# A change to a kernel

A Trainium2 kernel in Tile for eight cores. Each change is traced through the code before it is run; then its result is given, and at the end why.

## The kernel

This version passes the check below.

~~~python
import numpy as np
import ml_dtypes
from concourse import bass, mybir
from concourse.libnrt import get_dma_mask_from_physical, logical_to_physical_core_id, CoreAddress
F32 = mybir.dt.float32
BF = mybir.dt.bfloat16
U32 = mybir.dt.uint32
ACT = mybir.ActivationFunctionType
OP = mybir.AluOpType
AX = mybir.AxisListType
NCH = 16
CT = 98
KS = 24
NE = 8
D = 128
TOK = NCH * CT
CAP = 1024
ITERS = 2
KP = 32
PAY = 26
GROUPS = [list(range(8))]
def input_shard_spec():
    return {"x": (("core_a", "core_b", "hbm"), None, None, None)}
def _const_table():
    p = np.arange(128)
    cols = {}
    cols["ident"] = np.eye(128)
    cols["mean"] = np.full((128, 128), 1.0 / 128)
    cols["g8"] = (p[:, None] % 8 == p[None, :] % 8)
    chunk = 4 * (p // 8 % 4) + p // 32
    cols["s16"] = (chunk[:, None] == np.arange(16)[None, :])
    cols["me"] = (p[:, None] % 8 == np.arange(8)[None, :])
    cols["mc4"] = (chunk[:, None] % 4 == np.arange(4)[None, :])
    sel = np.zeros((128, 4, 8))
    sel[p, chunk // 4, p % 8] = 1
    cols["selge"] = sel.reshape(128, 32)
    cols["cent"] = np.eye(128) - 1.0 / 128
    cols["mc16"] = (p[:, None] // 8 == np.arange(16)[None, :])
    cols["io98"] = np.tile(np.arange(98.0)[None, :], (128, 1))
    off, at = {}, 0
    for k, v in cols.items():
        off[k] = (at, at + v.shape[1])
        at += v.shape[1]
    arr = np.concatenate([np.asarray(v, np.float32) for v in cols.values()], 1)
    return arr.astype(ml_dtypes.bfloat16), off
def _const32():
    p = np.arange(128)
    cols = {}
    cols["iop"] = p[:, None].astype(np.float32)
    frac = np.array([0.25, 0.5, 0.75, 1.0, 0.0])
    lo, wd = np.array([-0.3, 1.3]), np.array([1.9, -1.9])
    cols["ta"] = np.tile(lo[0] + wd[0] * frac, (128, 1))
    cols["tb"] = np.tile(lo[1] + wd[1] * frac, (128, 1))
    cols["sa"] = np.tile(1.9 * np.array([4.0, 1.0, 2.0, 3.0]) / 16, (128, 1))
    cols["ident"] = np.eye(128)
    cols["g8"] = (p[:, None] % 8 == p[None, :] % 8)
    cols["g8m"] = (p[:, None] % 8 == p[None, :] % 8) / 128.0
    cols["mc16"] = (p[:, None] // 8 == np.arange(16)[None, :])
    cols["io32"] = np.tile(np.arange(32.0)[None, :], (128, 1))
    off, at = {}, 0
    for k, v in cols.items():
        off[k] = (at, at + v.shape[1])
        at += v.shape[1]
    return np.concatenate([np.asarray(v, np.float32) for v in cols.values()], 1), off
def kernel(tc, ins, outs):
    nc = tc.nc
    E = mybir.EngineType
    with tc.sbuf_pool(name="cst", bufs=1) as cst, tc.sbuf_pool(name="wk", bufs=1) as wk, \
            tc.sbuf_pool(name="rot", bufs=4) as rot, tc.psum_pool(name="ps", bufs=2) as ps:
        with tc.manual_schedule(engines={E.PE, E.DVE, E.Activation, E.Pool}):
            _body(tc, nc, ins, outs[0], cst, wk, rot, ps)
def _body(tc, nc, ins, out, cst, wk, rot, ps):
    PE, DV, AC, PO = nc.tensor, nc.vector, nc.scalar, nc.gpsimd
    x_d = ins["x"]
    cb_np, cbo = _const_table()
    cf_np, cfo = _const32()
    cb_d = nc.inline_tensor(cb_np, name="cb_table")
    cf_d = nc.inline_tensor(cf_np, name="cf_table")
    def bo():
        return ps.tile([128, 512], F32, name="o", bufs=3)
    def bh():
        return ps.tile([128, 512], F32, name="h", bufs=3)
    def by():
        return ps.tile([128, 512], F32, name="y", bufs=2)
    x_sb = wk.tile([128, 2, 784], BF, name="x_sb")
    cb = cst.tile([128, cb_np.shape[1]], BF, name="cb")
    cf = cst.tile([128, cf_np.shape[1]], F32, name="cf")
    dw = cst.tile([128, 9], BF, name="dw")
    prow = cst.tile([10, 128], BF, name="prow")
    pw = cst.tile([128, 128], BF, name="pw")
    wr = cst.tile([128, 8], BF, name="wr")
    b2r = cst.tile([128, 128], BF, name="b2r")
    w1 = cst.tile([128, NE, 512], BF, name="w1")
    w1l = cst.tile([128, NE, 512], BF, name="w1l")
    w1p = cst.tile([128, NE, 512], BF, name="w1p")
    w2 = cst.tile([128, NE, 4, 128], BF, name="w2")
    names = ["bn1_v", "bn2_v", "bn1_g", "bn2_g", "dw_b", "bn1_m", "bn1_b", "pw_b", "bn2_m", "bn2_b"]
    def row(eng, n):
        i = names.index(n)
        eng.dma_start(out=prow[i:i + 1, :], in_=ins["L0_conv_" + n][:].unsqueeze(0))
    nc.sync.dma_start(out=x_sb[:, 0, :], in_=x_d[0].rearrange("c h w -> c (h w)"))
    AC.dma_start(out=cb[:], in_=cb_d[:])
    PO.dma_start(out=dw[:], in_=ins["L0_conv_dw_w"][:].rearrange("c o h w -> c (o h w)"))
    nc.sync.dma_start(out=x_sb[:, 1, :], in_=x_d[1].rearrange("c h w -> c (h w)"))
    row(AC, "bn1_v")
    row(AC, "bn2_v")
    AC.preload_act_table_set("natural_log_exp_and_others")
    row(PO, "bn2_g")
    row(PO, "pw_b")
    row(PO, "bn2_m")
    for n in ["bn1_g", "dw_b", "bn1_m", "bn1_b", "bn2_b"]:
        row(nc.sync, n)
    PO.dma_start(out=pw[:], in_=ins["L0_conv_pw_w"][:].rearrange("o i h w -> o (i h w)"))
    PO.dma_start(out=wr[:], in_=ins["L0_ffn_Wr"][:])
    nc.sync.dma_start(out=cf[:], in_=cf_d[:])
    nc.sync.dma_start(out=w1[:], in_=ins["L0_ffn_W1"][:].rearrange("e d f -> d e f"))
    nc.sync.dma_start(out=w1l[0:127, :, :],
                      in_=ins["L0_ffn_W1"][:, 127, :].unsqueeze(0).to_broadcast([127, NE, 512]))
    nc.sync.dma_start(out=w1p[127:128, :, :], in_=ins["L0_ffn_b1"][:].unsqueeze(0))
    nc.sync.dma_start(out=w2[:], in_=ins["L0_ffn_W2"][:].rearrange("e (p t) d -> p e t d", t=4))
    PO.dma_start(out=b2r[:], in_=ins["L0_ffn_b2"][:].unsqueeze(0).to_broadcast([16, 8, 128]))
    def CB(k):
        return cb[:, cbo[k][0]:cbo[k][1]]
    def CF(k):
        return cf[:, cfo[k][0]:cfo[k][1]]
    wsrc = cst.tile([128, 512], BF, name="wsrc")
    DV.memset(wsrc[:], 0.0)
    eps = cst.tile([128, 4], F32, name="eps")
    DV.memset(eps[:, 0:1], 1e-6)
    DV.memset(eps[:, 1:2], 1e-5)
    DV.memset(eps[:, 2:3], float(np.float32(np.e)))
    wcf = cst.tile([128, 8], F32, name="wcf")
    wcb = cst.tile([128, 16], BF, name="wcb")
    xpad = wk.tile([128, 2, 30, 30], BF, name="xpad")
    DV.memset(xpad[:], 0.0)
    hT = [wk.tile([128, 4, 8, KP], BF, name="hT%d" % i) for i in range(3)]
    for t in hT:
        DV.memset(t[:], 0.0)
    xT = wk.tile([CT, NCH, D], BF, name="xT")
    PO.memset(xT[:, :, 127:128], 1.0)
    idxf = wk.tile([128, KP], BF, name="idxf")
    wVp = wk.tile([128, KP], BF, name="wVp")
    PO.memset(idxf[:], -1.0)
    PO.memset(wVp[:], 0.0)
    pay = wk.tile([128, PAY], F32, name="pay")
    PO.memset(pay[:, 24:26], 0.0)
    sel = cst.tile([128, NCH, CT], BF, name="sel")
    PO.tensor_copy(sel[:], CB("s16").unsqueeze(2).to_broadcast([128, NCH, CT]))
    b2c = cst.tile([128, NCH, D], BF, name="b2c")
    def w1sub(e):
        PO.tensor_tensor(w1p[0:127, e, :], w1[0:127, e, :], w1l[0:127, e, :], OP.subtract)
    prm = cst.tile([128, 10], F32, name="prm")
    P_ = {n: prm[:, i:i + 1] for i, n in enumerate(names)}
    sc = cst.tile([128, 8], F32, name="sc")
    bias1, bias2 = sc[:, 0:1], sc[:, 1:2]
    inv = sc[:, 6:8]
    inv1, inv2 = sc[:, 6:7], sc[:, 7:8]
    diag = cst.tile([128, 9, 128], BF, name="diag")
    pws = cst.tile([128, 128], BF, name="pws")
    pwt = cst.tile([128, 128], BF, name="pwt")
    h1 = wk.tile([128, 2, 784], BF, name="h1")
    am = wk.tile([128, 8], F32, name="am")
    pwm = wk.tile([128, 2, 128], BF, name="pwm")
    h2 = wk.tile([128, 2, 784], F32, name="h2")
    xcs, sqs, vps, rss, cps, pps = {}, {}, {}, {}, {}, {}
    def hs(i):
        return slice(392 * i, 392 * i + 392)
    warm = bh()
    for _ in range(7):
        PE.matmul(warm[:, 0:512], lhsT=wsrc[:, 0:128], rhs=wsrc[:], start=True, stop=True)
    def cen(i):
        xcs[i] = bo() if i < 3 else by()
        PE.matmul(xcs[i][:, 0:392], lhsT=CB("cent"), rhs=x_sb[:, i // 2, hs(i % 2)], start=True, stop=True)
    def sq(i):
        sqs[i] = rot.tile([128, 392], BF, name="sq")
        AC.activation(sqs[i][:], xcs[i][:, 0:392], ACT.Square)
    def var(i):
        vps[i] = bh()
        PE.matmul(vps[i][:, 0:392], lhsT=CB("mean"), rhs=sqs[i][:], start=True, stop=True)
    def ln(i):
        rss[i] = rot.tile([128, 392], F32, name="rs")
        AC.activation(rss[i][:], vps[i][:, 0:392], ACT.Ln, bias=eps[:, 0:1])
    def ex(i):
        AC.activation(rss[i][:], rss[i][:], ACT.Exp, scale=-0.5)
    def xhat(i):
        b, hh = divmod(i, 2)
        DV.tensor_tensor(xpad[:, b, 1 + 14 * hh:15 + 14 * hh, 1:29],
                         xcs[i][:, 0:392].rearrange("p (h w) -> p h w", w=28),
                         rss[i][:].rearrange("p (h w) -> p h w", w=28), OP.mult)
    def conv(i, t0=0, t1=9):
        b, hh = divmod(i, 2)
        if t0 == 0:
            cps[i] = bo()
        for t in range(t0, t1):
            dy, dx = divmod(t, 3)
            PE.matmul(cps[i][:, 0:392].rearrange("p (h w) -> p h w", w=28), lhsT=diag[:, t, :],
                      rhs=xpad[:, b, 14 * hh + dy:14 * hh + dy + 14, dx:dx + 28], start=t == 0, stop=t == 8)
    def h1e(i):
        b, hh = divmod(i, 2)
        AC.activation(h1[:, b, hs(hh)], cps[i][:, 0:392], ACT.Relu, bias=bias1, scale=inv1)
    def max1(i):
        b, hh = divmod(i, 2)
        jk = rot.tile([128, 392], BF, name="jk1")
        DV.tensor_scalar(jk[:], h1[:, b, hs(hh)], 1.0, am[:, i - 1:i] if hh else 0.0, OP.mult, OP.max,
                         accum_out=am[:, i:i + 1])
    def mask1(b):
        DV.scalar_tensor_tensor(pwm[:, b, :], am[:, 2 * b + 1:2 * b + 2].to_broadcast([128, 128]), 4.0, pwt[:],
                                OP.is_ge, OP.mult)
    def pwc(b):
        for hh in range(2):
            i = 2 * b + hh
            pps[i] = bh()
            PE.matmul(pps[i][:, 0:392], lhsT=pwm[:, b, :], rhs=h1[:, b, hs(hh)], start=True, stop=True)
    def h2e(i):
        AC.activation(h2[:, i // 2, hs(i % 2)], pps[i][:, 0:392], ACT.Relu, bias=bias2)
    h2h = wk.tile([128, TOK], BF, name="h2h")
    def max2(i):
        b, hh = divmod(i, 2)
        jk = rot.tile([128, 392], BF, name="jk1")
        DV.tensor_scalar(jk[:], h2h[:, hs(i)] if b else h2[:, b, hs(hh)], 1.0, am[:, 3 + i:4 + i] if hh else 0.0, OP.mult, OP.max,
                         accum_out=am[:, 4 + i:5 + i])
    cm = wk.tile([128, 2, 128], BF, name="cm")
    wcm = wk.tile([128, 2, 16], BF, name="wcm")
    dm = wk.tile([128, 2, 128], BF, name="dm")
    def mk_(dst, src, b):
        DV.scalar_tensor_tensor(dst, am[:, 5 + 2 * b:6 + 2 * b].to_broadcast(list(dst.shape)), 0.001, src,
                                OP.is_ge, OP.mult)
    def maskw(b):
        mk_(cm[:, b, :], CB("cent"), b)
        mk_(wcm[:, b, :], wcb[:], b)
    mkc = wk.tile([128, 2], F32, name="mkc")
    def maskd(b):
        DV.tensor_scalar(mkc[:, b:b + 1], am[:, 5 + 2 * b:6 + 2 * b], 0.001, None, OP.is_ge)
        mk_(dm[:, b, :], CB("ident"), b)
    t32 = wk.tile([128, 4, 2, CT], F32, name="t32")
    def resid(q):
        b, hh = divmod(q, 2)
        sl = slice(392 * hh, 392 * hh + 196)
        DV.scalar_tensor_tensor(t32[:, q, :, :].rearrange("p c j -> p (c j)"), h2[:, b, sl], mkc[:, b:b + 1],
                                x_sb[:, b, sl], OP.mult, OP.add)
    def dummy(tile, n, w=512):
        for _ in range(n):
            PE.matmul(tile[:, 0:w], lhsT=wsrc[:, 0:128], rhs=wsrc[:, 0:w], start=True, stop=True)
    h2l = wk.tile([128, TOK], BF, name="h2l")
    ssq = wk.tile([CT, NCH], F32, name="ssq")
    rstd = wk.tile([CT, NCH], F32, name="rstd")
    LT = wk.tile([CT, NCH, 8], F32, name="LT")
    LP = wk.tile([CT, 4, 4, 8], F32, name="LP")
    xf = x_sb[:].rearrange("p b s -> p (b s)")
    cts = {}
    tk = {}
    def hi_(eng, i):
        if eng is AC:
            AC.activation(h2h[:, hs(i)], pps[i][:, 0:392], ACT.Relu, bias=bias2)
        else:
            eng.tensor_copy(h2h[:, hs(i)], h2[:, i // 2, hs(i % 2)])
    def lo_(eng, i):
        eng.tensor_tensor(h2l[:, hs(i)], h2[:, i // 2, hs(i % 2)], h2h[:, hs(i)], OP.subtract)
    def tok_mm(q, part):
        if part == 0:
            cts[q] = bo() if q < 3 else bh()
        src = (xf, h2h, h2l)[part]
        cen_, wca = (CB("cent"), wcb) if part == 0 else (cm[:, q // 2, :], wcm[:, q // 2, :])
        for k in range(4):
            c = 4 * q + k
            sl = slice(CT * c, CT * c + CT)
            n = 8 if part == 2 else 16
            lo8 = tk["ps"][0:CT, 16 * c:16 * c + n]
            PE.matmul(cts[q][0:CT, 128 * k:128 * k + 128], lhsT=src[:, sl], rhs=cen_,
                      start=part == 0 and k == 0, stop=part == 2 and k == 3)
            if part == 0 and q < 2 or part == 1 and q >= 2:
                PE.matmul(lo8, lhsT=xf[:, sl], rhs=wcb[:], start=c % 8 == 0, stop=False)
            if part:
                PE.matmul(lo8, lhsT=src[:, sl], rhs=wca[:, 0:n], start=False, stop=part == 2 and c % 8 == 7)
    s2 = {}
    def sqa(q, acc):
        s2[q] = rot.tile([CT, 512], F32, name="s2")
        if acc:
            for k in range(4):
                AC.activation(s2[q][:, 128 * k:128 * k + 128], cts[q][0:CT, 128 * k:128 * k + 128], ACT.Square,
                              accum_out=ssq[:, 4 * q + k:4 * q + k + 1])
        else:
            AC.activation(s2[q][:], cts[q][0:CT, :], ACT.Square)
    def red(q):
        DV.tensor_reduce(ssq[:, 4 * q:4 * q + 4], s2[q][:].rearrange("p (k d) -> p k d", d=D), AX.X, OP.add)
    def rst(b):
        bs = slice(8 * b, 8 * b + 8)
        AC.activation(rstd[:, bs], ssq[:, bs], ACT.Ln, bias=eps[0:CT, 1:2], scale=1.0 / D)
        AC.activation(rstd[:, bs], rstd[:, bs], ACT.Exp, scale=-0.5)
    def ltn():
        tv = tk["ps"][0:CT, 0:256].rearrange("p (c h e) -> p c h e", h=2, e=8)
        DV.tensor_reduce(LT[:], tv.rearrange("p c h e -> p c e h"), AX.X, OP.add)
    def ltm():
        DV.tensor_tensor(LP[:].rearrange("p r q e -> p q r e"), LT[:].rearrange("p (q r) e -> p q r e", r=4),
                         rstd[:].rearrange("p (q r) -> p q r", r=4).unsqueeze(3).to_broadcast([CT, 4, 4, 8]),
                         OP.mult)
    def xte(q, ks=range(4)):
        for k in ks:
            c = 4 * q + k
            AC.activation(xT[:, c, 0:127], cts[q][0:CT, 128 * k:128 * k + 127], ACT.Copy, scale=rstd[:, c:c + 1])
    def xted(q, ks=range(4)):
        for k in ks:
            c = 4 * q + k
            DV.tensor_scalar(xT[:, c, 0:127], cts[q][0:CT, 128 * k:128 * k + 127], rstd[:, c:c + 1], None, OP.mult)
    for t in range(9):
        DV.tensor_scalar(diag[:, t, :], CB("ident"), dw[:, t:t + 1], None, OP.mult)
    cen(0)
    cen(1)
    cen(2)
    cen(3)
    sq(0)
    sq(1)
    sq(2)
    sq(3)
    var(0)
    var(1)
    pp = by()
    PE.matmul(pp[:, 0:10], lhsT=prow[:], rhs=CB("ident")[0:10, 0:10], start=True, stop=True)
    PE.matmul(pp[:, 16:24], lhsT=CB("mean"), rhs=wr[:], start=True, stop=True)
    DV.tensor_copy(prm[:], pp[:, 0:10])
    tl = rot.tile([128, 2], F32, name="tl")
    ln(0)
    ex(0)
    var(2)
    var(3)
    ln(1)
    ex(1)
    AC.activation(tl[:], prm[:, 0:2], ACT.Ln, bias=eps[:, 1:2])
    AC.activation(tl[:], tl[:], ACT.Exp, scale=-0.5)
    xhat(0)
    xhat(1)
    DV.tensor_mul(inv, tl[:], prm[:, 2:4])
    DV.tensor_scalar(pws[:], pw[:], inv2, None, OP.mult)
    DV.tensor_sub(sc[:, 4:5], P_["dw_b"], P_["bn1_m"])
    DV.tensor_sub(sc[:, 5:6], P_["pw_b"], P_["bn2_m"])
    for _ in range(6):
        PE.matmul(pp[:, 256:512], lhsT=wsrc[:, 0:128], rhs=wsrc[:, 0:256], start=True, stop=True)
    cps[0] = bo()
    for t in range(3):
        PE.matmul(cps[0][:, 0:392].rearrange("p (h w) -> p h w", w=28), lhsT=diag[:, t, :],
                  rhs=xpad[:, 0, 0:14, t:t + 28], start=t == 0, stop=False)
    conv(0, 3)
    PE.matmul(pp[:, 128:256], lhsT=pws[:], rhs=CB("ident"), start=True, stop=True)
    DV.scalar_tensor_tensor(bias1, sc[:, 4:5], inv1, P_["bn1_b"], OP.mult, OP.add)
    DV.scalar_tensor_tensor(bias2, sc[:, 5:6], inv2, P_["bn2_b"], OP.mult, OP.add)
    DV.tensor_copy(pwt[:], pp[:, 128:256])
    DV.tensor_sub(wcf[:], wr[:], pp[:, 16:24])
    DV.tensor_copy(wcb[:, 0:8], wcf[:])
    DV.tensor_sub(wcb[:, 8:16], wcf[:], wcb[:, 0:8])
    ln(2)
    ln(3)
    ex(2)
    ex(3)
    xhat(2)
    xhat(3)
    h1e(0)
    conv(1)
    max1(0)
    h1e(1)
    max1(1)
    mask1(0)
    conv(2)
    pwc(0)
    conv(3)
    h1e(2)
    max1(2)
    h2e(0)
    max2(0)
    h2e(1)
    max2(1)
    maskw(0)
    h1e(3)
    max1(3)
    mask1(1)
    PO.tensor_tensor(b2c[:], b2r[:].unsqueeze(1).to_broadcast([128, NCH, D]),
                     CB("s16").unsqueeze(2).to_broadcast([128, NCH, D]), OP.mult)
    w1sub(0)
    w1sub(1)
    hi_(PO, 0)
    lo_(PO, 0)
    hi_(PO, 1)
    lo_(PO, 1)
    w1sub(2)
    tk["ps"] = by()
    tok_mm(0, 0)
    tok_mm(1, 0)
    tok_mm(2, 0)
    pwc(1)
    hi_(AC, 2)
    hi_(AC, 3)
    h2e(2)
    h2e(3)
    max2(2)
    tok_mm(3, 0)
    tok_mm(0, 1)
    tok_mm(1, 1)
    tok_mm(0, 2)
    tok_mm(1, 2)
    max2(3)
    maskw(1)
    lo_(DV, 2)
    lo_(PO, 3)
    w1sub(3)
    w1sub(4)
    w1sub(5)
    w1sub(6)
    w1sub(7)
    tok_mm(2, 1)
    tok_mm(2, 2)
    tok_mm(3, 1)
    tok_mm(3, 2)
    sqa(0, False)
    red(0)
    sqa(1, True)
    rst(0)
    maskd(0)
    maskd(1)
    resid(0)
    xted(0)
    sqa(2, False)
    red(2)
    sqa(3, True)
    ltn()
    rst(1)
    ltm()
    resid(1)
    l_ps = by()
    dmy = bh()
    dummy(dmy, 6)
    PE.transpose(l_ps[:, 0:CT], LP[:].rearrange("p r q e -> p (r q e)"), CF("ident")[0:CT, 0:CT])
    dummy(dmy, 9)
    xte(1)
    xte(2, [0, 1])
    L = wk.tile([128, CT], F32, name="L")
    V, S = pay[:, 0:24], pay[:, 24:25]
    idx = wk.tile([128, KS], U32, name="idx")
    nv0 = wk.tile([128, 1], F32, name="nv0")
    cur = l_ps[:, 0:CT]
    for r in range(3):
        v8 = V[:, 8 * r:8 * r + 8]
        DV.max(v8, cur)
        if r == 0:
            DV.tensor_scalar(nv0[:], V[:, 0:1], -1.0, None, OP.mult)
        if r < 2:
            nxt = rot.tile([128, CT], F32, name="lrep")
            DV.match_replace(nxt[:], v8, cur, -3.0e38)
        DV.max_index(idx[:, 8 * r:8 * r + 8], v8, cur)
        if r < 2:
            cur = nxt[:]
    eL = wk.tile([128, CT], F32, name="eL")
    eV = wk.tile([128, KS], F32, name="eV")
    AC.activation(eL[:], l_ps[:, 0:CT], ACT.Exp, bias=nv0[:], accum_out=S)
    AC.copy(L[:], l_ps[:, 0:CT])
    xte(2, [2, 3])
    AC.activation(eV[:], V, ACT.Exp, bias=nv0[:])
    G = wk.tile([128, 8, PAY], F32, name="G")
    with tc.collective(replica_groups=GROUPS, shared_outs=[G[:]], sems=1) as cc:
        inc = cc.remote_dma_broadcast_einops(G[:], pay[:], remote_sem=cc.sems[0], repeat="R p f -> S p R f")
        cc.wait_inc(cc.sems[0], inc, acquire=[G[:]])
    GV = G[:, :, 0:24]
    AC.preload_act_table_set("gelu_and_others")
    R = wk.tile([128, NE, KS], BF, name="R")
    DV.tensor_tensor(R[:], idx[:].unsqueeze(1).to_broadcast([128, NE, KS]),
                     CB("me").unsqueeze(2).to_broadcast([128, NE, KS]), OP.mult)
    DV.tensor_copy(idxf[:, 0:KS], idx[:])
    resid(2)
    ix_d = nc.dram_tensor("ix_d", [128, KS], BF)
    PB = wk.tile([CT, 8, NE * KS], BF, name="PB")
    nc.sync.dma_start(out=ix_d[:], in_=idxf[:, 0:KS])
    for c4 in range(4):
        nc.sync.dma_start(out=PB[:, 2 * c4:2 * c4 + 2, :].rearrange("p c s -> p (c s)"),
                          in_=ix_d[32 * c4 + 16:32 * c4 + 32, :].flatten().unsqueeze(0).to_broadcast([CT, 384]))
    ix4 = wk.tile([128, 4, KP], BF, name="ix4")
    Pm = wk.tile([CT, NCH, NE * KS], BF, name="Pm")
    X = wk.tile([128, NE, 2, 8, KS], BF, name="X")
    PT = wk.tile([128, 32, CT], BF, name="PT")
    icol = wk.tile([128, 32], F32, name="icol")
    ibs = {}
    st = {}
    def ib_a():
        for j in range(4):
            ibs[0, j] = bo() if j < 3 else by()
        for k in range(2):
            for j in range(4):
                rs = slice(32 * j, 32 * j + 32)
                PE.matmul(ibs[0, j][0:CT, 192 * k:192 * k + 192], lhsT=sel[rs, 4 * k + j, :],
                          rhs=R[rs, :, :].rearrange("p e k -> p (e k)"), start=True, stop=True,
                          tile_position=(32 * j, 0))
    def pm(hf, c4, a=0, b=192):
        s0 = 8 * hf + 2 * c4
        DV.tensor_scalar(Pm[:, s0:s0 + 2, a:b], ibs[hf, c4][0:CT, 0:384].rearrange("p (k s) -> p k s", k=2)[:, :, a:b],
                         CF("iop")[0:CT, :], None, OP.is_equal)
    def pmb(cp):
        DV.tensor_scalar(Pm[:, 8 + 4 * cp:12 + 4 * cp, :], PB[:, 4 * cp:4 * cp + 4, :], CF("iop")[0:CT, :], None,
                         OP.is_equal)
    def gx(hf, eh, cp, bank):
        xs = bank()
        for i in range(4):
            c4, k = 2 * cp + i // 2, i % 2
            PE.matmul(xs[:, 96 * i:96 * i + 96], lhsT=xT[:, 8 * hf + 4 * k + c4, :],
                      rhs=Pm[:, 8 * hf + 4 * cp + i, 96 * eh:96 * eh + 96], start=True, stop=True)
        AC.copy(X[:, 4 * eh:4 * eh + 4, hf, 4 * cp:4 * cp + 4, :].rearrange("p e c s -> p c e s"),
                xs[:, 0:384].rearrange("p (c e s) -> p c e s", c=4, e=4))
    def ptb(j):
        PO.tensor_scalar(PT[:, j, :], CB("io98"), icol[:, j:j + 1], None, OP.is_equal)
    def pre_p():
        st["sm"] = bo()
        PE.matmul(st["sm"][:, 0:16].rearrange("p (r k) -> p r k", k=2), lhsT=CF("g8m"), rhs=G[:, :, 7:9],
                  start=True, stop=True)
    ib_a()
    for c4 in range(2):
        pm(0, c4, 0, 96)
    dummy(dmy, 2)
    xte(3, [0])
    gx(0, 0, 0, bh)
    for c4 in range(2, 4):
        pm(0, c4, 0, 96)
    DV.tensor_tensor(ix4[:], idxf[:].unsqueeze(1).to_broadcast([128, 4, KP]),
                     CB("mc4").unsqueeze(2).to_broadcast([128, 4, KP]), OP.mult)
    dummy(dmy, 2)
    gx(0, 0, 1, by)
    xte(3, [1])
    ic_ps = bh()
    PE.matmul(ic_ps[:, 0:32], lhsT=ix4[:].rearrange("p c k -> p (c k)"), rhs=CB("selge"), start=True, stop=True)
    pm(0, 0, 96, 192)
    DV.tensor_copy(icol[:], ic_ps[:, 0:32])
    resid(3)
    pre_p()
    for j in range(8):
        ptb(j)
    t0 = wk.tile([128, 5], F32, name="t0")
    sw = wk.tile([128, 4], F32, name="sw")
    def pre_b():
        mm = wk.tile([128, 2], F32, name="mm")
        tb = wk.tile([128, 5], F32, name="tb")
        DV.tensor_reduce(mm[:], st["sm"][:, 0:16].rearrange("p (r k) -> p k r", k=2), AX.X, OP.add)
        DV.tensor_scalar(tb[:], CF("tb"), mm[:, 1:2], None, OP.mult)
        DV.scalar_tensor_tensor(t0[:], CF("ta"), mm[:, 0:1], tb[:], OP.mult, OP.add)
        st["mm"] = mm
    def pre_c():
        DV.tensor_scalar(gd[:], st["mm"][:, 0:1], st["mm"][:, 1:2], None, OP.subtract)
        DV.tensor_scalar(sw[:], CF("sa"), gd[:], None, OP.mult)
    gd = wk.tile([128, 1], F32, name="gd")
    cn = wk.tile([128, 2, 4], BF, name="cn")
    nb = wk.tile([128, 8], F32, name="nb")
    def count_v(k):
        for i in range(3):
            jk = rot.tile([128, 8, KS], BF, name="jk")
            if k == 0:
                DV.tensor_scalar(jk[:], GV, t0[:, i:i + 1], 0.0, OP.is_ge, OP.add, accum_out=cn[:, 0, i:i + 1])
            else:
                DV.scalar_tensor_tensor(jk[:], GV, st["lo"],
                                        sw[:, i + 1:i + 2].unsqueeze(2).to_broadcast([128, 8, KS]),
                                        OP.subtract, OP.is_ge, accum_out=cn[:, 1, i:i + 1])
    def count_hi():
        jk = rot.tile([128, 8, KS], BF, name="jk")
        DV.tensor_scalar(jk[:], GV, t0[:, 3:4], 0.0, OP.is_ge, OP.add, accum_out=cn[:, 1, 3:4])
    def hi_p():
        PE.matmul(st["sm"][:, 40:41], lhsT=CB("g8"), rhs=cn[:, 1, 3:4], start=True, stop=True)
    def count_p(k):
        st["n_ps"] = st["sm"][:, 16 + 8 * k:24 + 8 * k]
        PE.matmul(st["n_ps"][:, 0:3], lhsT=CB("g8"), rhs=cn[:, k, 0:3], start=True, stop=True)
    def update(k):
        jn = rot.tile([128, 4], F32, name="jn")
        lo2 = rot.tile([128, 1], F32, name="lo2")
        DV.tensor_scalar(jn[:, 0:3], st["n_ps"][:, 0:3], CAP - 0.5, 0.0, OP.is_ge, OP.add, accum_out=jn[:, 3:4])
        DV.tensor_copy(nb[:, 3 * k:3 * k + 3], st["n_ps"][:, 0:3])
        DV.scalar_tensor_tensor(lo2[:], jn[:, 3:4], sw[:, k:k + 1], t0[:, 4:5] if k == 0 else st["lo"], OP.mult, OP.add)
        st["lo"] = lo2[:]
    def gmax_v():
        gm = wk.tile([128, 1], F32, name="gm")
        gmx = wk.tile([128, 16], BF, name="gmx")
        DV.tensor_reduce(gm[:], G[:, :, 0:1], AX.XY, OP.max)
        DV.tensor_scalar(gmx[:], CB("mc16"), gm[:], None, OP.mult)
        st["gmx"] = gmx
    def gmax_p():
        st["g_ps"] = st["sm"][:, 32:48]
        PE.matmul(st["g_ps"], lhsT=CB("g8"), rhs=st["gmx"][:], start=True, stop=True)
    def pre_e():
        ng = wk.tile([128, 1], F32, name="ng")
        m9 = wk.tile([128, 9], F32, name="m9")
        e8 = wk.tile([128, 9], F32, name="e8")
        DV.tensor_reduce(ng[:], st["g_ps"], AX.X, OP.max)
        DV.tensor_scalar(m9[:, 0:8], G[:, :, 0:1].squeeze(2), ng[:], None, OP.subtract)
        DV.tensor_scalar(m9[:, 8:9], V[:, 0:1], ng[:], None, OP.subtract)
        PO.tensor_tensor(e8[:], eps[:, 2:3].to_broadcast([128, 9]), m9[:], OP.pow)
        st.update(e8=e8)
    def z_v():
        e8 = st["e8"]
        zr = wk.tile([128, 8], F32, name="zr")
        zp = wk.tile([128, 1], F32, name="zp")
        zh = wk.tile([128, 2], BF, name="zh")
        DV.scalar_tensor_tensor(zr[:], e8[:, 0:8], 1.0, G[:, :, 24:25].squeeze(2), OP.mult, OP.mult, accum_out=zp[:])
        st.update(zh=zh, zp=zp)
    def z_w():
        DV.tensor_copy(st["zh"][:, 0:1], st["zp"][:])
    def z_x():
        DV.tensor_sub(st["zh"][:, 1:2], st["zp"][:], st["zh"][:, 0:1])
    def z_p():
        st["z_ps"] = bh()[:, 0:2]
        PE.matmul(st["z_ps"], lhsT=CB("g8"), rhs=st["zh"][:], start=True, stop=True)
    eLf = wk.tile([128, CT], F32, name="eLf")
    fz = wk.tile([128, 2], F32, name="fz")
    DVl = wk.tile([128, KS], F32, name="DVl")
    DLl = wk.tile([128, CT], F32, name="DLl")
    def z_0():
        DV.tensor_scalar(DVl[:], V, st["lo"], None, OP.subtract)
    def z_1():
        DV.tensor_reduce(fz[:, 0:1], st["z_ps"], AX.X, OP.add)
    def z_2():
        DV.reciprocal(fz[:, 0:1], fz[:, 0:1])
    def z_3():
        DV.tensor_mul(fz[:, 1:2], fz[:, 0:1], st["e8"][:, 8:9])
    Dg = wk.tile([128, 8, KS], F32, name="Dg")
    s32 = wk.tile([128, 32], F32, name="s32")
    def fin_a():
        w = sw[:, 1:2]
        Qv = wk.tile([128, 8, KS], F32, name="Qv")
        q8 = wk.tile([128, 8], F32, name="q8")
        qx = wk.tile([128, 16, 8], F32, name="qx")
        DV.tensor_scalar(Dg[:], GV, st["lo"], None, OP.subtract)
        DV.scalar_tensor_tensor(Qv[:], Dg[:], w, Dg[:], OP.is_lt, OP.mult)
        DV.max(q8[:], Qv[:].rearrange("p r k -> p (r k)"))
        DV.tensor_tensor(qx[:], q8[:].unsqueeze(1).to_broadcast([128, 16, 8]),
                         CF("mc16").unsqueeze(2).to_broadcast([128, 16, 8]), OP.mult)
        st["qx"] = qx
    def fin_p():
        st["q_ps"] = st["sm"][:, 128:256]
        PE.matmul(st["q_ps"], lhsT=CF("g8"), rhs=st["qx"][:].rearrange("p c i -> p (c i)"),
                  start=True, stop=True)
    mi = wk.tile([128, 1], F32, name="mi")
    nlt = wk.tile([128, 8], F32, name="nlt")
    def fin_1():
        DV.tensor_copy(nb[:, 6:7], st["sm"][:, 40:41])
    def fin_2():
        DV.scalar_tensor_tensor(nlt[:, 0:7], nb[:, 0:7], CAP - 0.5, nb[:, 0:7], OP.is_lt, OP.mult)
    def fin_3():
        DV.tensor_reduce(mi[:], nlt[:, 0:7], AX.X, OP.max)
    def fin_4():
        DV.tensor_scalar(mi[:], mi[:], -1.0, CAP - 1.0, OP.mult, OP.add)
    def fin_b(gaps, r0, r1):
        qp = st["q_ps"]
        for r in range(r0, r1):
            DV.max(s32[:, 8 * r:8 * r + 8], qp)
            gaps[2 * r]()
            if r < 3:
                q2 = rot.tile([128, 128], F32, name="q2")
                DV.match_replace(q2[:], s32[:, 8 * r:8 * r + 8], qp, -3.0e38)
                qp = q2[:]
                st["q_ps"] = qp
                gaps[2 * r + 1]()
        if r1 < 4:
            return
        th = wk.tile([128, 1], F32, name="th")
        thr = wk.tile([128, 1], F32, name="thr")
        jp = wk.tile([128, 32], F32, name="jp")
        DV.scalar_tensor_tensor(jp[:], CF("io32"), mi[:], s32[:], OP.is_equal, OP.mult, accum_out=th[:])
        DV.scalar_tensor_tensor(thr[:], sw[:, 1:2], -1e-6, th[:], OP.mult, OP.add)
        st["thr"] = thr
    PTw = wk.tile([128, 32, CT], BF, name="PTw")
    wd = wk.tile([128, CT], BF, name="wd")
    wcol = wk.tile([128, 32], F32, name="wcol")
    def weights():
        thr = st["thr"]
        DV.scalar_tensor_tensor(wVp[:, 0:KS], DVl[:], thr[:], eV[:], OP.is_ge, OP.mult)
        wv4 = wk.tile([128, 4, KP], BF, name="wv4")
        DV.scalar_tensor_tensor(wv4[:], wVp[:].unsqueeze(1).to_broadcast([128, 4, KP]), fz[:, 1:2],
                                CB("mc4").unsqueeze(2).to_broadcast([128, 4, KP]), OP.mult, OP.mult)
        st["wv4"] = wv4
        DV.tensor_scalar(DLl[:], L[:], st["lo"], None, OP.subtract)
        DV.tensor_scalar(eLf[:], eL[:], fz[:, 1:2], None, OP.mult)
        DV.scalar_tensor_tensor(wd[:], DLl[:], thr[:], eLf[:], OP.is_ge, OP.mult)
    def weights_p():
        wc_ps = st["sm"][:, 256:288]
        PE.matmul(wc_ps, lhsT=st["wv4"][:].rearrange("p c k -> p (c k)"), rhs=CB("selge"),
                  start=True, stop=True)
        DV.tensor_copy(wcol[:], wc_ps)
    def ptw(eng, g, lo=0, hi=8):
        a, b = 8 * g + lo, 8 * g + hi
        eng.tensor_tensor(PTw[:, a:b, :], PT[:, a:b, :],
                          wcol[:, a:b].unsqueeze(2).to_broadcast([128, hi - lo, CT]), OP.mult)
    Y = wk.tile([128, 4, NE, D], BF, name="Y")
    yps = {}
    def unit(u):
        return (0, u) if u < 8 else (u // 4 - 1, 2 * (u % 4))
    def ffn1(u):
        pt, e = unit(u)
        h = hT[u % 3]
        for pr in range(2):
            hp = bh()
            if pt:
                xv = X[:, e + pr, 1, :, :].rearrange("p (c g) k -> p g c k", g=2)[:, pt - 1, :, :]
                for ft in range(4):
                    PE.matmul(hp[:, 96 * ft:96 * ft + 96].rearrange("p (c s) -> p c s", c=4),
                              lhsT=w1p[:, e + pr, :].rearrange("d (p t) -> d p t", t=4)[:, :, ft], rhs=xv,
                              start=True, stop=True)
                AC.activation(h[:, :, 4 * pr:4 * pr + 4, 0:KS],
                              hp[:, 0:384].rearrange("p (t c k) -> p t c k", t=4, k=KS), ACT.Gelu)
                continue
            xv = X[:, e, 0, :, :].rearrange("p (c g) k -> p g c k", g=2)
            for k in range(2):
                PE.matmul(hp[:, 256 * k:256 * k + 192].rearrange("p (g c s) -> p g c s", g=2, c=4),
                          lhsT=w1p[:, e, :].rearrange("d (p t) -> d p t", t=4)[:, :, 2 * pr + k], rhs=xv,
                          start=True, stop=True)
            AC.activation(h[:, 2 * pr:2 * pr + 2, :, 0:KS],
                          hp[:].rearrange("p (t s) -> p t s", t=2)[:, :, 0:192].rearrange(
                              "p t (c k) -> p t c k", k=KS), ACT.Gelu)
    def ffn2(u):
        pt, e = unit(u)
        h = hT[u % 3]
        yps[u] = by()
        for g in range(2):
            for ft in range(4):
                PE.matmul(yps[u][:, 128 * g:128 * g + 128],
                          lhsT=h[:, ft, 4 * g:4 * g + 4, :].rearrange("p c k -> p (c k)"),
                          rhs=w2[:, e + g if pt else e, ft, :], start=ft == 0, stop=ft == 3)
    def yev(u, eng):
        pt, e = unit(u)
        o_ = Y[:, 1 + pt, e:e + 2, :] if pt else Y[:, 0:2, e, :]
        i_ = yps[u][:, 0:256].rearrange("p (g d) -> p g d", d=D)
        if eng is DV:
            DV.tensor_copy(o_, i_)
        else:
            AC.copy(o_, i_)
    ob = wk.tile([128, TOK], BF, name="ob")
    cps_ = {}
    def comb_a(hf, g):
        if (hf, g) == (1, 1):
            cps_[3] = [bh(), bh(), by(), by()]
        elif g == 0:
            cps_[2 * hf] = [bo(), bo(), bo(), bh()]
            cps_[2 * hf + 1] = cps_[2 * hf]
    def comb_t(hf, g):
        for si, src in enumerate((xf, h2h)):
            for c4 in range(2, 4):
                c = 8 * hf + 4 * g + c4
                PE.matmul(cps_[2 * hf + g][c4][:, 98 * g:98 * g + 98], lhsT=dm[:, hf, :] if si else CB("ident"),
                          rhs=src[:, CT * c:CT * c + CT], start=si == 0, stop=False)
    def comb_y(hf, g):
        for c4 in range(4):
            c, rs = 8 * hf + 4 * g + c4, slice(32 * c4, 32 * c4 + 32)
            PE.matmul(cps_[2 * hf + g][c4][:, 98 * g:98 * g + 98], lhsT=b2c[rs, c, :], rhs=wd[rs, :],
                      start=c4 < 2, stop=False, tile_position=(32 * c4, 0))
        for e in range(NE):
            for c4 in range(4):
                rs = slice(32 * c4, 32 * c4 + 32)
                PE.matmul(cps_[2 * hf + g][c4][:, 98 * g:98 * g + 98], lhsT=Y[rs, 2 * hf + g, e, :],
                          rhs=PTw[rs, 8 * (2 * hf + g) + e, :], start=False,
                          stop=e == NE - 1, tile_position=(32 * c4, 0))
    def comb_o(hf, g, n=1):
        for c4 in range(4):
            c = 8 * hf + 4 * g + c4
            o_ = ob[:, 784 * hf:784 * hf + 784].rearrange("p (g c j) -> p g c j", g=2, c=4)[:, g:g + n, c4, :]
            i_ = cps_[2 * hf + g][c4][:, 98 * g:98 * g + 98 * n].rearrange("p (g j) -> p g j", j=CT)
            if c4 < 2:
                DV.tensor_tensor(o_, i_, t32[:, 2 * hf + g:2 * hf + g + n, c4, :], OP.add)
            else:
                AC.copy(o_, i_)
    def dpt(j):
        DV.tensor_scalar(PTw[:, j, :], CB("io98"), icol[:, j:j + 1], wcol[:, j:j + 1], OP.is_equal, OP.mult)
    P_, A_, B_ = {}, {}, {}
    P_[0] = [lambda: xte(3, [2])]
    A_[0] = [pre_b, lambda: count_v(0), lambda: xte(3, [3])]
    A_[0] += [lambda c4=c4: pm(0, c4, 96, 192) for c4 in range(1, 4)]
    A_[1] = [lambda: count_p(0), pre_c, lambda: update(0), lambda: count_v(1)]
    B_[1] = [lambda: gx(0, 1, 0, bo), lambda: gx(0, 1, 1, bo), gmax_v, count_hi, lambda: pmb(0)]
    B_[1] += [lambda j=j: ptb(j) for j in range(8, 10)]
    A_[3] = [lambda: count_p(1), gmax_p, lambda: update(1), fin_a, pre_e, lambda: pmb(1)]
    A_[3] += [lambda j=j: ptb(j) for j in range(10, 16)]
    B_[3] = [lambda: gx(1, 0, 0, bo)]
    A_[5] = [fin_p, hi_p]
    B_[5] = [lambda: fin_b([fin_1, fin_2, fin_3, fin_4], 0, 2), lambda: gx(1, 0, 1, bo)]
    A_[6] = [lambda: gx(1, 1, 0, bo), lambda: fin_b([None] * 4 + [z_v, z_w, z_x], 2, 4)]
    A_[7] = [lambda: gx(1, 1, 1, bo), z_p, z_0, z_1, z_2, z_3, weights]
    B_[8] = [weights_p, lambda: ptw(PO, 1, 4, 8), lambda: ptw(DV, 0), lambda: ptw(DV, 1, 0, 4)]
    B_[9] = [lambda j=j: dpt(j) for j in range(16, 20)]
    B_[10] = [lambda: comb_a(0, 0), lambda: comb_t(0, 0), lambda: comb_y(0, 0), lambda: comb_t(0, 1),
              lambda: comb_y(0, 1), lambda: comb_o(0, 0, 2)]
    A_[11] = [lambda j=j: dpt(j) for j in range(20, 24)]
    B_[11] = [lambda j=j: dpt(j) for j in range(24, 28)]
    B_[12] = [lambda j=j: dpt(j) for j in range(28, 32)]
    A_[13] = [lambda: comb_a(1, 0), lambda: comb_t(1, 0), lambda: comb_y(1, 0), lambda: comb_o(1, 0)]
    dvy = {7, 9, 10, 11, 12, 13, 14}
    ffn1(0)
    for u in range(16):
        for f in P_.get(u, []):
            f()
        if u + 1 < 16:
            ffn1(u + 1)
        for f in A_.get(u, []):
            f()
        if u:
            yev(u - 1, DV if u - 1 in dvy else AC)
        ffn2(u)
        for f in B_.get(u, []):
            f()
    yev(15, AC)
    comb_a(1, 1)
    comb_t(1, 1)
    comb_y(1, 1)
    comb_o(1, 1)
    recv = wk.tile([128, 8, TOK], BF, name="recv")
    pid = nc.sync.partition_id()
    pieces = [(0, 392, 0, 64), (0, 392, 64, 128), (392, 392, 0, 128), (784, 392, 0, 128), (1176, 392, 0, 64),
              (1176, 392, 64, 128)]
    own = {0: 784, 3: 392, 4: 392}
    _send(tc, nc, out, ob, recv, pid, pieces, own)
def _send(tc, nc, out, ob, recv, pid, pieces, own):
    with tc.collective(replica_groups=GROUPS, shared_outs=[recv[:]], sems=len(pieces),
                       alternate_barrier_sems=True) as cc:
        for pc, (at, n, pa, pb) in enumerate(pieces):
            hf, q = divmod(at, 784)
            hs_ = slice(at, at + n)
            if pc in own:
                m = own[pc]
                nc.sync.dma_start(out=out[hf].rearrange("c h w -> c (h w)")[:, q:q + m], in_=ob[:, at:at + m],
                                  cond=pid == 0)
            for arm in tc.SwitchCoreId([mybir.EngineType.Pool], n=128):
                rank = arm.logical % 8
                p0 = logical_to_physical_core_id(arm.logical - rank, arm.node_id_4)
                if rank == 0:
                    tot = 0
                    if pc == 0:
                        cc.wait_entry_barrier(synchronizes=[])
                    for r in range(1, 8):
                        pr = logical_to_physical_core_id(arm.logical + r, arm.node_id_4)
                        tot += bin(get_dma_mask_from_physical(pr, p0)).count("1")
                    cc.wait_inc(cc.sems[pc], tot, acquire=[recv[pa:pb, :, hs_]])
                else:
                    dst = CoreAddress.from_physical(p0)
                    mask = get_dma_mask_from_physical(int(arm) % 128, p0)
                    cc.remote_dma(recv[pa:pb, rank, hs_], ob[pa:pb, hs_], remote_sem=cc.sems[pc], pid=dst.pnc,
                                  routing_id=dst.rid, dma_engine_mask=mask)
            nc.sync.dma_start(out=out[2 + hf:16:2].rearrange("r c h w -> c r (h w)")[pa:pb, :, q:q + n],
                              in_=recv[pa:pb, 1:8, hs_], cond=pid == 0)
~~~

## The check

Each version is built for the chip and then run in the instruction-level simulator with its race detector on. The run must end, and the outputs must be finite and agree with the reference within bounds. A version can fail by a data race, a semaphore race, a deadlock, NaN or inf, wrong values, a read of memory that it has not written, or a refusal by the build. The simulator fills memory that was never written with NaN and refuses most reads of bytes that still belong to an earlier tile. Tile gives a tile its slot at its first write; tiles of one tag take their slots in the order in which the code first writes them, while other ready work may be reordered; a deadlock over slots is found when the kernel is built.

## Change 1, to the kernel above

~~~diff
--- before.py
+++ after.py
@@ -130,7 +130,8 @@
     DV.memset(eps[:, 1:2], 1e-5)
     DV.memset(eps[:, 2:3], float(np.float32(np.e)))
     wcf = cst.tile([128, 8], F32, name="wcf")
-    wcb = cst.tile([128, 16], BF, name="wcb")
+    cw = cst.tile([128, 144], BF, name="cw")
+    wcb = cw[:, 128:144]
     xpad = wk.tile([128, 2, 30, 30], BF, name="xpad")
     DV.memset(xpad[:], 0.0)
     hT = [wk.tile([128, 4, 8, KP], BF, name="hT%d" % i) for i in range(3)]
@@ -144,6 +145,7 @@
     PO.memset(wVp[:], 0.0)
     pay = wk.tile([128, PAY], F32, name="pay")
     PO.memset(pay[:, 24:26], 0.0)
+    PO.tensor_copy(cw[:, 0:128], CB("cent"))
     sel = cst.tile([128, NCH, CT], BF, name="sel")
     PO.tensor_copy(sel[:], CB("s16").unsqueeze(2).to_broadcast([128, NCH, CT]))
     b2c = cst.tile([128, NCH, D], BF, name="b2c")
@@ -219,15 +221,13 @@
         jk = rot.tile([128, 392], BF, name="jk1")
         DV.tensor_scalar(jk[:], h2h[:, hs(i)] if b else h2[:, b, hs(hh)], 1.0, am[:, 3 + i:4 + i] if hh else 0.0, OP.mult, OP.max,
                          accum_out=am[:, 4 + i:5 + i])
-    cm = wk.tile([128, 2, 128], BF, name="cm")
-    wcm = wk.tile([128, 2, 16], BF, name="wcm")
+    cwm = wk.tile([128, 2, 144], BF, name="cwm")
     dm = wk.tile([128, 2, 128], BF, name="dm")
     def mk_(dst, src, b):
         DV.scalar_tensor_tensor(dst, am[:, 5 + 2 * b:6 + 2 * b].to_broadcast(list(dst.shape)), 0.001, src,
                                 OP.is_ge, OP.mult)
     def maskw(b):
-        mk_(cm[:, b, :], CB("cent"), b)
-        mk_(wcm[:, b, :], wcb[:], b)
+        mk_(cwm[:, b, :], cw[:], b)
     mkc = wk.tile([128, 2], F32, name="mkc")
     def maskd(b):
         DV.tensor_scalar(mkc[:, b:b + 1], am[:, 5 + 2 * b:6 + 2 * b], 0.001, None, OP.is_ge)
@@ -256,52 +256,51 @@
             eng.tensor_copy(h2h[:, hs(i)], h2[:, i // 2, hs(i % 2)])
     def lo_(eng, i):
         eng.tensor_tensor(h2l[:, hs(i)], h2[:, i // 2, hs(i % 2)], h2h[:, hs(i)], OP.subtract)
-    def tok_mm(q, part):
+    banks = [(0, 1, 2), (3, 4, 5), (6, 7), (8, 9, 10), (11, 12, 13), (14, 15)]
+    where = {c: (b, k) for b, cs in enumerate(banks) for k, c in enumerate(cs)}
+    def tok_mm(b, part):
         if part == 0:
-            cts[q] = bo() if q < 3 else bh()
+            cts[b] = bo() if b < 3 else by() if b < 5 else bh()
         src = (xf, h2h, h2l)[part]
-        cen_, wca = (CB("cent"), wcb) if part == 0 else (cm[:, q // 2, :], wcm[:, q // 2, :])
-        for k in range(4):
-            c = 4 * q + k
-            sl = slice(CT * c, CT * c + CT)
-            n = 8 if part == 2 else 16
-            lo8 = tk["ps"][0:CT, 16 * c:16 * c + n]
-            PE.matmul(cts[q][0:CT, 128 * k:128 * k + 128], lhsT=src[:, sl], rhs=cen_,
-                      start=part == 0 and k == 0, stop=part == 2 and k == 3)
-            if part == 0 and q < 2 or part == 1 and q >= 2:
-                PE.matmul(lo8, lhsT=xf[:, sl], rhs=wcb[:], start=c % 8 == 0, stop=False)
-            if part:
-                PE.matmul(lo8, lhsT=src[:, sl], rhs=wca[:, 0:n], start=False, stop=part == 2 and c % 8 == 7)
+        n = 136 if part == 2 else 144
+        w = cw[:, 0:n] if part == 0 else cwm[:, b // 3, 0:n]
+        for k, c in enumerate(banks[b]):
+            PE.matmul(cts[b][0:CT, 144 * k:144 * k + n], lhsT=src[:, CT * c:CT * c + CT], rhs=w,
+                      start=part == 0 and k == 0, stop=part == 2 and k == len(banks[b]) - 1)
+    def blk(b):
+        n = len(banks[b])
+        return cts[b][0:CT, 0:144 * n].rearrange("p (k f) -> p k f", f=144)
+    def tok(c):
+        b, k = where[c]
+        return cts[b][0:CT, 144 * k:144 * k + 127]
     s2 = {}
-    def sqa(q, acc):
-        s2[q] = rot.tile([CT, 512], F32, name="s2")
+    def sqa(b, acc):
+        s2[b] = rot.tile([CT, 3, D], F32, name="s2")
+        n = len(banks[b])
         if acc:
-            for k in range(4):
-                AC.activation(s2[q][:, 128 * k:128 * k + 128], cts[q][0:CT, 128 * k:128 * k + 128], ACT.Square,
-                              accum_out=ssq[:, 4 * q + k:4 * q + k + 1])
+            for k, c in enumerate(banks[b]):
+                AC.activation(s2[b][:, k, :], blk(b)[:, k, 0:128], ACT.Square, accum_out=ssq[:, c:c + 1])
         else:
-            AC.activation(s2[q][:], cts[q][0:CT, :], ACT.Square)
-    def red(q):
-        DV.tensor_reduce(ssq[:, 4 * q:4 * q + 4], s2[q][:].rearrange("p (k d) -> p k d", d=D), AX.X, OP.add)
-    def rst(b):
-        bs = slice(8 * b, 8 * b + 8)
-        AC.activation(rstd[:, bs], ssq[:, bs], ACT.Ln, bias=eps[0:CT, 1:2], scale=1.0 / D)
-        AC.activation(rstd[:, bs], rstd[:, bs], ACT.Exp, scale=-0.5)
-    def ltn():
-        tv = tk["ps"][0:CT, 0:256].rearrange("p (c h e) -> p c h e", h=2, e=8)
-        DV.tensor_reduce(LT[:], tv.rearrange("p c h e -> p c e h"), AX.X, OP.add)
+            AC.activation(s2[b][:, 0:n, :], blk(b)[:, :, 0:128], ACT.Square)
+    def red(b):
+        c, n = banks[b][0], len(banks[b])
+        DV.tensor_reduce(ssq[:, c:c + n], s2[b][:, 0:n, :], AX.X, OP.add)
+    def rst():
+        AC.activation(rstd[:], ssq[:], ACT.Ln, bias=eps[0:CT, 1:2], scale=1.0 / D)
+        AC.activation(rstd[:], rstd[:], ACT.Exp, scale=-0.5)
+    def ltn(b):
+        c, n = banks[b][0], len(banks[b])
+        DV.tensor_reduce(LT[:, c:c + n, :], blk(b)[:, :, 128:144].rearrange("p k (h e) -> p k e h", h=2), AX.X, OP.add)
     def ltm():
         DV.tensor_tensor(LP[:].rearrange("p r q e -> p q r e"), LT[:].rearrange("p (q r) e -> p q r e", r=4),
                          rstd[:].rearrange("p (q r) -> p q r", r=4).unsqueeze(3).to_broadcast([CT, 4, 4, 8]),
                          OP.mult)
-    def xte(q, ks=range(4)):
-        for k in ks:
-            c = 4 * q + k
-            AC.activation(xT[:, c, 0:127], cts[q][0:CT, 128 * k:128 * k + 127], ACT.Copy, scale=rstd[:, c:c + 1])
-    def xted(q, ks=range(4)):
-        for k in ks:
-            c = 4 * q + k
-            DV.tensor_scalar(xT[:, c, 0:127], cts[q][0:CT, 128 * k:128 * k + 127], rstd[:, c:c + 1], None, OP.mult)
+    def xte(*cs):
+        for c in cs:
+            AC.activation(xT[:, c, 0:127], tok(c), ACT.Copy, scale=rstd[:, c:c + 1])
+    def xted(*cs):
+        for c in cs:
+            DV.tensor_scalar(xT[:, c, 0:127], tok(c), rstd[:, c:c + 1], None, OP.mult)
     for t in range(9):
         DV.tensor_scalar(diag[:, t, :], CB("ident"), dw[:, t:t + 1], None, OP.mult)
     cen(0)
@@ -369,68 +368,67 @@
     h2e(1)
     max2(1)
     maskw(0)
+    hi_(AC, 0)
     h1e(3)
+    hi_(AC, 1)
     max1(3)
     mask1(1)
     PO.tensor_tensor(b2c[:], b2r[:].unsqueeze(1).to_broadcast([128, NCH, D]),
                      CB("s16").unsqueeze(2).to_broadcast([128, NCH, D]), OP.mult)
     w1sub(0)
-    w1sub(1)
-    hi_(PO, 0)
     lo_(PO, 0)
-    hi_(PO, 1)
     lo_(PO, 1)
-    w1sub(2)
-    tk["ps"] = by()
-    tok_mm(0, 0)
-    tok_mm(1, 0)
-    tok_mm(2, 0)
+    for b in (0, 1, 3, 4, 2):
+        tok_mm(b, 0)
+    tok_mm(0, 1)
     pwc(1)
+    tok_mm(5, 0)
     hi_(AC, 2)
     hi_(AC, 3)
     h2e(2)
     h2e(3)
     max2(2)
-    tok_mm(3, 0)
-    tok_mm(0, 1)
     tok_mm(1, 1)
-    tok_mm(0, 2)
-    tok_mm(1, 2)
+    tok_mm(2, 1)
+    for b in range(3):
+        tok_mm(b, 2)
     max2(3)
     maskw(1)
     lo_(DV, 2)
     lo_(PO, 3)
-    w1sub(3)
-    w1sub(4)
-    w1sub(5)
-    w1sub(6)
-    w1sub(7)
-    tok_mm(2, 1)
-    tok_mm(2, 2)
+    for e in range(1, 8):
+        w1sub(e)
+    for b in range(3):
+        sqa(b, b == 2)
     tok_mm(3, 1)
+    tok_mm(4, 1)
+    tok_mm(5, 1)
     tok_mm(3, 2)
-    sqa(0, False)
+    tok_mm(4, 2)
+    tok_mm(5, 2)
     red(0)
-    sqa(1, True)
-    rst(0)
+    red(1)
+    sqa(3, False)
+    sqa(4, False)
+    sqa(5, True)
+    for b in range(3):
+        ltn(b)
+    red(3)
+    red(4)
+    ltn(3)
+    ltn(4)
+    ltn(5)
+    rst()
+    ltm()
     maskd(0)
     maskd(1)
-    resid(0)
-    xted(0)
-    sqa(2, False)
-    red(2)
-    sqa(3, True)
-    ltn()
-    rst(1)
-    ltm()
-    resid(1)
-    l_ps = by()
+    l_ps = bh()
     dmy = bh()
     dummy(dmy, 6)
     PE.transpose(l_ps[:, 0:CT], LP[:].rearrange("p r q e -> p (r q e)"), CF("ident")[0:CT, 0:CT])
     dummy(dmy, 9)
-    xte(1)
-    xte(2, [0, 1])
+    xted(0, 1)
+    xte(2, 3, 4, 5, 6, 7)
     L = wk.tile([128, CT], F32, name="L")
     V, S = pay[:, 0:24], pay[:, 24:25]
     idx = wk.tile([128, KS], U32, name="idx")
@@ -451,7 +449,7 @@
     eV = wk.tile([128, KS], F32, name="eV")
     AC.activation(eL[:], l_ps[:, 0:CT], ACT.Exp, bias=nv0[:], accum_out=S)
     AC.copy(L[:], l_ps[:, 0:CT])
-    xte(2, [2, 3])
+    xte(8, 9, 10)
     AC.activation(eV[:], V, ACT.Exp, bias=nv0[:])
     G = wk.tile([128, 8, PAY], F32, name="G")
     with tc.collective(replica_groups=GROUPS, shared_outs=[G[:]], sems=1) as cc:
@@ -511,15 +509,15 @@
     for c4 in range(2):
         pm(0, c4, 0, 96)
     dummy(dmy, 2)
-    xte(3, [0])
+    xte(11)
     gx(0, 0, 0, bh)
     for c4 in range(2, 4):
         pm(0, c4, 0, 96)
     DV.tensor_tensor(ix4[:], idxf[:].unsqueeze(1).to_broadcast([128, 4, KP]),
                      CB("mc4").unsqueeze(2).to_broadcast([128, 4, KP]), OP.mult)
     dummy(dmy, 2)
-    gx(0, 0, 1, by)
-    xte(3, [1])
+    gx(0, 0, 1, bh)
+    xte(12)
     ic_ps = bh()
     PE.matmul(ic_ps[:, 0:32], lhsT=ix4[:].rearrange("p c k -> p (c k)"), rhs=CB("selge"), start=True, stop=True)
     pm(0, 0, 96, 192)
@@ -759,8 +757,8 @@
     def dpt(j):
         DV.tensor_scalar(PTw[:, j, :], CB("io98"), icol[:, j:j + 1], wcol[:, j:j + 1], OP.is_equal, OP.mult)
     P_, A_, B_ = {}, {}, {}
-    P_[0] = [lambda: xte(3, [2])]
-    A_[0] = [pre_b, lambda: count_v(0), lambda: xte(3, [3])]
+    P_[0] = [lambda: xte(13)]
+    A_[0] = [pre_b, lambda: count_v(0), lambda: xte(14, 15)]
     A_[0] += [lambda c4=c4: pm(0, c4, 96, 192) for c4 in range(1, 4)]
     A_[1] = [lambda: count_p(0), pre_c, lambda: update(0), lambda: count_v(1)]
     B_[1] = [lambda: gx(0, 1, 0, bo), lambda: gx(0, 1, 1, bo), gmax_v, count_hi, lambda: pmb(0)]
@@ -771,7 +769,7 @@
     A_[5] = [fin_p, hi_p]
     B_[5] = [lambda: fin_b([fin_1, fin_2, fin_3, fin_4], 0, 2), lambda: gx(1, 0, 1, bo)]
     A_[6] = [lambda: gx(1, 1, 0, bo), lambda: fin_b([None] * 4 + [z_v, z_w, z_x], 2, 4)]
-    A_[7] = [lambda: gx(1, 1, 1, bo), z_p, z_0, z_1, z_2, z_3, weights]
+    A_[7] = [lambda: gx(1, 1, 1, bo), z_p, z_0, z_1, z_2, z_3, weights, lambda: resid(0), lambda: resid(1)]
     B_[8] = [weights_p, lambda: ptw(PO, 1, 4, 8), lambda: ptw(DV, 0), lambda: ptw(DV, 1, 0, 4)]
     B_[9] = [lambda j=j: dpt(j) for j in range(16, 20)]
     B_[10] = [lambda: comb_a(0, 0), lambda: comb_t(0, 0), lambda: comb_y(0, 0), lambda: comb_t(0, 1),
~~~

### Trace

**1. Inventory, in diff order.**
- `cw` [128,144] BF replaces the `wcb` tile. `wcb` becomes the view `cw[:, 128:144]`.
- A Pool copy writes `cw[:, 0:128]` from `cent`.
- `cwm` [128,2,144] replaces `cm` and `wcm`; `maskw` is one instruction.
- `tok_mm` works on six banks of 3,3,2,3,3,2 chunks. `cts` takes `o` for 0-2, `y` for 3-4, `h` for 5. The logits share each chunk's 144-column block.
- `sqa`, `red`, `rst`, `ltn`, `xte`, `xted` are reindexed. `s2` is now [98,3,128], tag bufs 4, six tiles.
- Schedule: `hi_` 0 and 1 move from Pool to ACT, the `w1sub` calls move, and `maskd` and `resid(0)`, `resid(1)` come later. `l_ps` moves from `y` to `h`.
- `gx(0,0,1)` moves from `by` to `bh`; the `xte` calls for 11-15 are renumbered.

**2. Who writes `cw` before its reads?** Columns 0-127 come from Pool's `PO.tensor_copy(cw[:, 0:128], CB("cent"))`. Columns 128-143 come from `DV.tensor_copy(wcb[:, 0:8], wcf[:])` and `DV.tensor_sub(wcb[:, 8:16], ...)`. All three stand above the first `tok_mm` and `maskw(0)`. The view is taken before the first write, but it still names tile `cw`, so dependencies follow it. `cm` and `wcm` have no remaining reader: `comb_t` uses `dm`. In `maskw`'s call of `mk_` the shapes are [128,144] throughout, and `am` broadcasts from [128,1].

**3. Matmul arithmetic.** For b=0, k=0,1,2 the outputs start at columns 0, 144, 288 and end at 432. That is 1728 bytes, inside one 2 KiB bank. Banks 2 and 5 end at 288. The mask index `b // 3` is 0 for chunks 0-7 and 1 for 8-15, matching 784 = 8·98 columns per image. Part 2 uses `n = 136`, giving `cent` plus the high half of the router weights, as the old `n = 8` did. The old code added xf·wcb once per chunk, in part 0 or part 1; the new code adds it once, in part 0.

**4. Does the single `start` per bank keep the sums?** Only k=0 of part 0 has start. The Trainium skill's PSUM page says that such a matmul clears the bits of the whole bank on the quadrants written, and that a later matmul without it overwrites where bits are clear and adds where they are set. Each later matmul has the same 98 partitions, hence the same four quadrants. So k=1 and k=2 overwrite in part 0, and parts 1 and 2 add. No second start enters a bank while its `cts` lives. Columns 136-143 keep the sum of parts 0 and 1, which is intended.

**5. `o` slots up to the tokens.** Occupants before are `cps` 1, 2, 3. `cts` 0, 1, 2 need `h1e(1)`, `h1e(2)`, `h1e(3)`. ACT runs `h2e(0)`, `h2e(1)`, `hi_(AC, 0)`, `h1e(3)`, `hi_(AC, 1)`, and none of these needs a token matmul. Later `ib_a` takes three `o` slots. The last readers are `xted(0, 1)` and `xte(2, ..., 7)`, all before it in the queues.

**6. `y` slots.** `xcs[3]` and `pp` are dead before `cts[3]`, `cts[4]`; the last read of `pp` is the `wcf` subtraction. `ibs[0, 3]` needs `cts[3]`, whose last read is `xte(8, 9, 10)` before the collective. `yps[0]` needs `cts[4]`, freed by `xte(13)` in `P_[0]`, ahead of `ffn2(0)`. `yps[1]` can take the slot of `ibs[0, 3]` after its last `pm` in `A_[0]`.

**7. Can the three `h` slots deadlock?** `pps[2]`, `pps[3]`, `cts[5]` need the free slot plus those of `pps[0]` and `pps[1]`, released by `hi_(AC, 0)` and `hi_(AC, 1)`. `l_ps` and `dmy` follow `hi_`/`h2e` of 2 and 3. Now `cts[5]`, `l_ps`, `dmy` fill the tag.

`gx(0, 0, 0, bh)` can take only the slot of `l_ps`, whose readers (round-0 max, match_replace, max_index, `eL`, the `L` copy) all precede. `gx(0, 0, 1, bh)` follows the last `dummy(dmy, 2)` and takes that slot. `ic_ps` takes the first `gx` slot after its ACT copy. The two tiles of `ffn1(0)` get the slots of the second `gx` and of `ic_ps`. `ffn1(1)` reuses those after the Gelus. `cts[5]` stays until `xte(14, 15)` in `A_[0]`, so two slots always rotate. No cycle.

**8. `s2`, six tiles over four slots.** `sqa(4)` is the fifth and `sqa(5)` the sixth. `s2[0]` and `s2[1]` are freed by `red(0)` and `red(1)`, which stand on DVE after `lo_(DV, 2)` and before anything that waits for `sqa(3)`. `s2[2]` has no reader at all. ACT's wait therefore ends.

**9. Coverage of `ssq`, `LT`, `xT`.**
- `ssq`: `red` 0, 1, 3, 4 fill 0-2, 3-5, 8-10, 11-13; accumulators of `sqa` 2 and 5 fill 6-7 and 14-15.
- `LT`: six `ltn` calls cover 0-15, each [98,n,8] from [98,n,8,2] with a single PSUM input.
- `xT`: 0-1 on DVE, then 2-7, 8-10, 11, 12, 13, 14-15 on ACT. `gx(0, ...)` reads chunks 0-7 only; `gx(1, ...)` first comes in `B_[3]`, after `A_[0]`.

`rst()` follows `red(4)` and `sqa(5)`, and `ltm()` follows `rst()`.

**10. Cross-engine cycle around `tok_mm(0, 1)` before `pwc(1)`.** It needs `maskw(0)` and `hi_(AC, 0)`, and both rest on `pwc(0)`. `pwc(1)` needs `mask1(1)`, from `h1e(3)`. DVE's order is `maskw(0)`, `max1(3)`, `mask1(1)`, with no wait on the tokens. Bank 1 covers h2h columns 294-587, so it needs `hi_(AC, 1)` too, which precedes `hi_(AC, 2)`. Pool's `lo_` 0 and 1 wait only for ACT.

**11. Changed rounding, moved residuals, space.** `hi_(AC, i)` applies the same Relu and bias to the same PSUM values and rounds to bf16 once; `lo_` subtracts that very tile. `resid(0)` and `resid(1)` in `A_[7]` read `mkc`, written by `maskd` long before, and write `t32` before `comb_o(0, 0, 2)` in `B_[10]`. `h2` and `x_sb` are never rewritten. SBUF shrinks: each `s2` slot drops from 2048 to 1536 bytes, while `cw` adds 256.

**12. Bank sharing by two engines.** `cts[0]` is read by DVE (`xted(0, 1)`) and ACT (`xte(2, ...)`). The PSUM page reports a collision error even for two readers. Both accesses lie within one tile, and Tile orders any same-bank pair of two engines within a tensor.

**13. Weighing.** No fault was found. The riskiest access is `gx(0, 0, 0, bh)` with `h` now full; it closes on `AC.copy(L[:], l_ps[:, 0:CT])` and the round-0 DVE reads, which free a slot. The next is the shared accumulation bank, closed by `start=part == 0 and k == 0`. The forecast is a pass; what remains open is a slot cycle overlooked in the long schedule.

Verdict before the run: it passes the check (chance of passing: 88 in 100).

### Result

The version passed the check.

## Why change 1 passed

A near version deadlocked:

~~~text
concourse.bass_interp.DeadlockException: Deadlock detected!
Tile y_544 (needed by I-545, InstMatmult from kernel.py::497) is waiting for a slot of tag 'y' (without tag= or offset=, a tile's tag is its name) of pool 'ps' (bufs=2); all of that tag's slots are held by y_354, y_519.
If the tiles on a line above must be live at the same time, raise bufs= for their tag or give some of them another tag.
Core 0, ins I-546, InstMatmult from kernel.py::497 deadlocked waiting for instruction I-545, InstMatmult from kernel.py::497 to start in instruction I-546
[cut]
~~~

From that version to this one:

~~~diff
--- before.py
+++ after.py
@@ -421,5 +421,6 @@
     rst()
     ltm()
-    resid(1)
+    maskd(0)
+    maskd(1)
     l_ps = bh()
     dmy = bh()
@@ -516,5 +517,5 @@
                      CB("mc4").unsqueeze(2).to_broadcast([128, 4, KP]), OP.mult)
     dummy(dmy, 2)
-    gx(0, 0, 1, by)
+    gx(0, 0, 1, bh)
     xte(12)
     ic_ps = bh()
@@ -757,6 +758,6 @@
         DV.tensor_scalar(PTw[:, j, :], CB("io98"), icol[:, j:j + 1], wcol[:, j:j + 1], OP.is_equal, OP.mult)
     P_, A_, B_ = {}, {}, {}
-    P_[0] = [lambda: xte(13, 14)]
-    A_[0] = [pre_b, lambda: count_v(0), lambda: xte(15)]
+    P_[0] = [lambda: xte(13)]
+    A_[0] = [pre_b, lambda: count_v(0), lambda: xte(14, 15)]
     A_[0] += [lambda c4=c4: pm(0, c4, 96, 192) for c4 in range(1, 4)]
     A_[1] = [lambda: count_p(0), pre_c, lambda: update(0), lambda: count_v(1)]
@@ -769,5 +770,5 @@
     B_[5] = [lambda: fin_b([fin_1, fin_2, fin_3, fin_4], 0, 2), lambda: gx(1, 0, 1, bo)]
     A_[6] = [lambda: gx(1, 1, 0, bo), lambda: fin_b([None] * 4 + [z_v, z_w, z_x], 2, 4)]
-    A_[7] = [lambda: gx(1, 1, 1, bo), z_p, z_0, z_1, z_2, z_3, weights]
+    A_[7] = [lambda: gx(1, 1, 1, bo), z_p, z_0, z_1, z_2, z_3, weights, lambda: resid(0), lambda: resid(1)]
     B_[8] = [weights_p, lambda: ptw(PO, 1, 4, 8), lambda: ptw(DV, 0), lambda: ptw(DV, 1, 0, 4)]
     B_[9] = [lambda j=j: dpt(j) for j in range(16, 20)]
~~~

The `y` tag has two slots. When `ib_a` runs, they hold `cts[4]` (chunks 11-13) and `ibs[0, 3]`, which took the slot of `cts[3]` after `xte(8, 9, 10)`. In the near version `gx(0, 0, 1, by)` asks for a third. The message has `y_544` waiting while `y_354` and `y_519` hold the tag; likely they are the `gx` tile, `cts[4]` and `ibs[0, 3]`.

Neither holder could let go. `cts[4]` still has `xte(12)` and chunk 13 to be read on ACT, behind the `AC.copy` that ends this same `gx`. `ibs[0, 3]` is read last by `pm(0, 3, 96, 192)` in `A_[0]`, behind `pre_b` on DVE, which needs `pre_p`, a matmul queued on PE behind the blocked one.

The rule comes from code and message: engine orders are fixed by `manual_schedule`, and a tile cannot start while every slot's last reader lies behind it.

`gx(0, 0, 1, bh)` avoids this. At that point `h` holds `cts[5]`, the `gx(0, 0, 0)` tile and `dmy`. The last read or write of `dmy` is the second `dummy(dmy, 2)`, just before on PE, so its slot comes free.

On a chip. No chip run of this version is shown, and a pass in the simulator leaves that open.

The trace in hindsight. Step 7 decided it: the second `gx` takes the slot left after "the last `dummy(dmy, 2)`", and two `h` slots keep rotating while `cts[5]` lives. Step 6 lists the `y` holders correctly, though no step says that the old `by` would have closed a cycle with `xte(12)`, and the last step calls `gx(0, 0, 0, bh)` the riskiest access instead. The result settles the open doubt about an overlooked slot cycle in the build, and the simulator found no fault in the shared `start` of step 4. No step rested on left-out lines.

To carry over. When chunks are regrouped into other PSUM banks, list for each tag the tiles still holding slots at every new first write, and check that at least one holder's last read or write does not wait, in any engine queue, behind the new tile's first write or its reader.
